# A change to a kernel

A Trainium2 kernel in raw Bass. Each change is traced through the code before it is run; then its result is given, and at the end why.

## The inputs

The reference program's inputs, by name, type and shape:

~~~text
x: float32 [16, 256, 512]
ctx_2048: float32 [16, 256, 512]
L0_attn_wq: float32 [512, 2048]
L0_attn_wk: float32 [512, 2048]
L0_attn_wv: float32 [512, 2048]
L0_attn_wo: float32 [2048, 512]
L0_xattn_gamma: float32 []
L0_ffn_router_w: float32 [512, 16]
L0_ffn_router_b: float32 [16]
L0_ffn_expert_w: float32 [512, 512]
L0_ffn_expert_b: float32 [512]
~~~

## The kernel

This version passes the check below. Parts that the changes do not touch are left out, as marked.

~~~python
import concourse.bass as bass
from concourse import mybir
from contextlib import ExitStack
import numpy as np
F32 = mybir.dt.float32
F32R = mybir.dt.float32r
BF16 = mybir.dt.bfloat16
I32 = mybir.dt.int32
ALU = mybir.AluOpType
ACT = mybir.ActivationFunctionType
AX = mybir.AxisListType
P = 128
B, L, D = 16, 256, 512
TILES = B * L // P
TB = L // P
CB = D // P
# ... lines 17 to 22 left out
XH, XD = 8, 32
XPT = P // XD
# ... lines 25 to 51 left out
def layer_norm_1(nc, x, w_all, xt, cst, wts):
# ... lines 53 to 56 left out
    with ctx:
        def sb(name, shape, dt):
            return ctx.enter_context(nc.sbuf_tensor(name, shape, dt))
        def sem(name):
            return ctx.enter_context(nc.semaphore(name))
# ... lines 62 to 83 left out
        def _(sp):
            def load_x(i):
                sp.dma_start(x_all[:, i * per:(i + 1) * per, :], xv[:, i * per:(i + 1) * per, :]).then_inc(s_x[i], 16)
# ... lines 87 to 89 left out
            load_x(0)
            load_w(0, 0)
            load_w(1, 1)
            for i in range(1, QUARTERS):
                load_x(i)
# ... lines 95 to 129 left out
        def _(dve):
            def stats(t):
                nc.vector.bn_stats(bn[:, t, :], x_all[:, t, :]).then_inc(s_bn, 1)
            def normed(n):
# ... lines 134 to 145 left out
            for i in range(QUARTERS):
# ... lines 147 to 153 left out
                normed(i * per)
                normed(i * per + 1)
                if i + 1 < QUARTERS:
                    dve.wait_ge(s_x[i + 1], 16)
                for n in range(i * per, (i + 1) * per):
                    if n + 2 < (i + 1) * per:
                        normed(n + 2)
# ... lines 161 to 191 left out
def self_attention(nc, x, w_all, rope, xt, x1, mv2, cst, wts):
    ident, identb, mask = cst["ident"], cst["identb"], cst["mask"]
    ctx = ExitStack()
    with ctx:
# ... lines 196 to 199 left out
        def sem(name):
            return ctx.enter_context(nc.semaphore(name))
# ... lines 202 to 226 left out
        s_xi, s_xo = sem("a_xi"), sem("a_xo")
# ... lines 228 to 284 left out
        def _(sp):
# ... lines 286 to 294 left out
            def load_xio(u):
                src = xv if u < PAIRS else x1
                for b in range(2):
                    sp.dma_start(xio[:, b, :, :], src[2 * (u % PAIRS) + b]).then_inc(s_xi, 16)
# ... lines 299 to 306 left out
            for s in range(0, LAST + 1):
                u, k = s // SLOTS, s % SLOTS
                for part in converted(s):
                    load_raw(*part)
# ... lines 311 to 322 left out
        def _(pool):
# ... lines 324 to 336 left out
            for s in range(FIRST, LAST + 1):
                if s - 1 in at and at[s - 1][0] in "QK":
                    turn_add(*at[s - 1])
                for part in converted(s):
                    w_rest(*part)
        @block.tensor
        def _(pe):
# ... lines 344 to 372 left out
            def out_projection(u, i):
# ... lines 374 to 378 left out
                for h in range(HG):
                    for k, (o, w) in enumerate(((ohi, whi), (ohi, wlo), (olo, whi))):
# ... lines 381 to 428 left out
        def _(act):
            def v_evac(u, i):
# ... lines 431 to 457 left out
            for s in range(0, LAST + 1):
                if s - 1 in at and at[s - 1][0] == "V":
                    v_evac(*at[s - 1][1:])
# ... lines 461 to 467 left out
                for part in converted(s):
                    w_round(*part)
        @block.vector
        def _(dve):
# ... lines 472 to 486 left out
            def residual(u, i):
                dve.wait_ge(s_xi, 32 * (u + 1))
                n = number["O", u, i]
                dve.wait_ge(s_blk, n + 1)
                row = xio[:, i // 2, i % 2, :]
                nc.vector.tensor_tensor(row, PJ[n % 3][:, :], row, ALU.add).then_inc(s_x1, 1)
                if u >= UNITS - PAIRS:
                    k = 4 * (u - (UNITS - PAIRS)) + i
                    dve.wait_ge(s_x1, 4 * u + i + 1)
                    nc.vector.bn_stats(bn[:, i, :], row).then_inc(s_bn, 1)
                    dve.wait_ge(s_bn, 2 * k + 1)
                    nc.vector.bn_aggr(mv2[:, k, :], bn[:, i, :]).then_inc(s_bn, 1)
            def maxima(a):
                dve.wait_ge(s_sc, a + 1)
                for t in range(TB):
                    lo, hi = (0, P) if t == 0 else (P, 3 * P)
                    nc.vector.tensor_reduce(nmx[:, a % 4, t:t + 1], SC[a % 2][:, lo:hi], AX.X, ALU.max,
                                            negate=True).then_inc(s_nmx, 1)
            def normalise(a):
                dve.wait_ge(s_exp, 2 * a + 2)
                nc.vector.reciprocal(rinv[:, a % 4, :], rsum[:, a % 4, :]).then_inc(s_ri, 1)
                dve.wait_ge(s_ri, a + 1)
                for t in range(TB):
                    lo, hi = (0, P) if t == 0 else (P, 3 * P)
                    nc.vector.tensor_scalar(pr[:, a % 4, lo:hi], pr[:, a % 4, lo:hi], rinv[:, a % 4, t:t + 1], None,
                                            ALU.mult).then_inc(s_pr, 1)
            def o_rest(u, h):
                dve.wait_ge(s_ohi, HG * u + h + 1)
                nc.vector.tensor_tensor(olo[:, h, :], OB[h % 2][:, :], ohi[:, h, :].bitcast(F32),
                                        ALU.subtract).then_inc(s_olo, 1)
            dve.wait_ge(s_trig, 16)
            for s in range(FIRST, LAST + 1):
                if s - 1 in at:
                    kind, u, i = at[s - 1]
                    if kind in "QK":
                        rope_mul(kind, u, i)
                    elif kind == "O":
                        residual(u, i)
                for ahead, h in REST_AT.get(s % SLOTS, ()):
                    if 0 <= s // SLOTS + ahead < UNITS:
                        o_rest(s // SLOTS + ahead, h)
                if s % 2 == 0 and 0 <= s // 2 < STEPS:
                    maxima(s // 2)
                if s % 2 and 0 <= (s - 1) // 2 < STEPS:
                    normalise((s - 1) // 2)
            dve.wait_ge(s_bn, 2 * TILES)
def cross_attention(nc, x1, ctx_in, gamma, sq, sk, mv2, mv3, x2, cst):
    ident = cst["ident"]
    ctx = ExitStack()
    with ctx:
        def sb(name, shape, dt):
            return ctx.enter_context(nc.sbuf_tensor(name, shape, dt))
        def pb(name):
            return ctx.enter_context(nc.psum_tensor(name, [P, 512], F32))
        def sem(name):
            return ctx.enter_context(nc.semaphore(name))
        PARTS = 3
        KS = PARTS * XD
        KM = KS + 2
        AHEAD = 6
        RING = 5
        STACKS = 3
        STEPS = CB * TILES
        gam = sb("gam", [P, 1], F32)
        tmp = sb("rs_tmp2", [P, 2, TILES], F32)
        rstd = sb("rstd2", [P, TILES], F32)
        shift = sb("shift2", [P, TILES], F32)
        cin = sb("cin", [P, 4, D], F32)
        xn = sb("xn2", [P, D], F32)
        qp = sb("qp", [P, 2, D], F32R)
        kp = sb("kp", [P, 2, D], F32R)
        qst = [sb(f"qst{i}", [P, XPT, D], F32R) for i in range(STACKS)]
        kst = [sb(f"kst{i}", [P, XPT, D], F32R) for i in range(STACKS)]
        vt = sb("vt", [P, 2, CB, P], F32)
        prt = [sb(f"xprt{i}", [P, XPT, D], F32) for i in range(RING)]
        nmx = sb("xnmx", [P, 2, XPT * CB], F32)
        mhi = sb("xmhi", [XPT * CB, P], F32R)
        mlo = sb("xmlo", [XPT * CB, P], F32R)
        ones = sb("xones", [P, XD], F32)
        rq = sb("xrq", [P, CB * XPT], F32)
        rrep = sb("xrrep", [P, CB, P], F32)
        osb = [sb(f"xosb{i}", [P, D], F32) for i in range(2)]
        ssb = sb("xssb", [P, D], F32)
        onm = sb("xonm", [P, D], F32)
        bn = sb("bn3", [P, 6], F32)
        SC = [pb(f"xsc{i}") for i in range(2)]
        ST = [pb(f"xst{i}") for i in range(2)]
        MX = pb("xmx")
        OB = pb("xob")
        SU = pb("xsu")
# ... lines 577 to 583 stand in the diff
        s_qw, s_kw = sem("x_qw"), sem("x_kw")
        s_st = [sem(f"x_st{i}") for i in range(STACKS)]
        s_row = [sem(f"x_row{i}") for i in range(STACKS)]
        s_ones = sem("x_ones")
        s_sc, s_mx = sem("x_sc"), sem("x_mx")
        s_mt, s_mhi, s_mlo = sem("x_mt"), sem("x_mhi"), sem("x_mlo")
        s_vt, s_vte = sem("x_vt"), sem("x_vte")
        s_ts, s_exp = sem("x_ts"), sem("x_exp")
        s_pv, s_add, s_su = sem("x_pv"), sem("x_add"), sem("x_su")
        s_oe, s_se = sem("x_oe"), sem("x_se")
        s_sq, s_ri, s_rr, s_rt = sem("x_sq"), sem("x_ri"), sem("x_rr"), sem("x_rt")
        s_on, s_x2, s_bn = sem("x_on"), sem("x_x2"), sem("x_bn")
        block = ctx.enter_context(nc.Block())
        cv = ctx_in.rearrange("b (t p) d -> (b t) p d", p=P)
        x1v = x1.rearrange("b p t d -> b t p d")
        FIRST, LAST = -4 * CB, CB * (TILES + 2) + 3
        def tile(n):
            return 0 <= n < TILES
# ... lines 602 to 616 stand in the diff
                sp.wait_ge(s_qw, 16 * m + 16)
                sp.wait_ge(s_kw, 16 * m + 16)
                if m >= STACKS:
                    sp.wait_ge(s_ts, 16 * (m - STACKS) + 16)
                qv = sq[m % 2].rearrange("h (j r) d -> h r j d", j=XPT)
                kv = sk[m % 2].rearrange("h (j r) d -> h r j d", j=XPT)
                for c in range(PARTS):
# ... lines 624 to 651 stand in the diff
            def pair_sum(n, k):
                s = CB * n + 2 * k
                a, b = prt[s % RING], prt[(s + 1) % RING]
                pool.wait_ge(s_pv, s + 1)
                for h in range(XPT):
                    pool.wait_ge(s_exp, 4 * (s + 1) + h + 1)
                    nc.gpsimd.tensor_tensor(a[:, h, :], a[:, h, :], b[:, h, :], ALU.add).then_inc(s_add, 1)
            def residual(n):
                pool.wait_ge(s_on, n + 1)
                nc.gpsimd.tensor_tensor(x2[:, n, :], onm[:, :], x2[:, n, :], ALU.add).then_inc(s_x2, 1)
            for i in range(STACKS):
# ... lines 663 to 677 stand in the diff
                m, h = g // CB, g % CB
                if h == 0 and q == 0:
                    pe.wait_ge(s_st[m % STACKS], 16 * 2 * PARTS * (m // STACKS + 1))
                if 4 * g + q >= 2:
                    pe.wait_ge(s_mx, 4 * g + q - 1)
                nc.tensor.matmul(SC[q % 2][:, :], qst[m % STACKS][0:KS, h, q * P:(q + 1) * P],
                                 kst[m % STACKS][0:KS, h, :], start=True, stop=True).then_inc(s_sc, 1)
            def transposed_scores(s, h):
                n, c = s // CB, s % CB
                if c == 0 and h == 0:
                    pe.wait_ge(s_row[n % STACKS], 32 * (n // STACKS + 1))
                if 4 * s + h >= 2:
                    pe.wait_ge(s_exp, 4 * s + h - 1)
                nc.tensor.matmul(ST[h % 2][:, :], kst[n % STACKS][0:KM, h, c * P:(c + 1) * P],
                                 qst[n % STACKS][0:KM, h, :], start=True, stop=True).then_inc(s_ts, 1)
            def weigh(s):
                n, c = s // CB, s % CB
                pe.wait_ge(s_exp, 4 * s + 4)
                pe.wait_ge(s_vte, n + 1)
                if c == 0:
                    pe.wait_ge(s_oe, n)
                for h in range(XPT):
                    rows = slice(XD * h, XD * (h + 1))
                    last = nc.tensor.matmul(OB[rows, :], vt[:, n % 2, c, rows], prt[s % RING][:, h, :],
                                            start=(c == 0), stop=(c == CB - 1))
                last.then_inc(s_pv, 1)
            def sums(n, k):
                pe.wait_ge(s_add, XPT * (2 * n + k + 1))
                if k == 0:
                    pe.wait_ge(s_se, n)
                for h in range(XPT):
                    rows = slice(XD * h, XD * (h + 1))
                    last = nc.tensor.matmul(SU[rows, :], ones[:, :], prt[(CB * n + 2 * k) % RING][:, h, :],
                                            start=(k == 0), stop=(k == 1))
                last.then_inc(s_su, 1)
            def values(n):
                pe.wait_ge(s_ci[n % 4], 16 * (n // 4 + 1))
                if n >= 2:
                    pe.wait_ge(s_ri, n - 1)
                for c in range(CB):
                    last = nc.tensor.transpose(VB[:, c * P:(c + 1) * P], cin[:, n % 4, c * P:(c + 1) * P], ident[:, :])
                last.then_inc(s_vt, 1)
            def max_transposes(n):
                pe.wait_ge(s_mx, 16 * n + 16)
                pe.wait_ge(s_mlo, n)
                nc.tensor.transpose(MX[0:XPT * CB, 0:P], nmx[:, n % 2, :], ident[:, :]).then_inc(s_mt, 1)
            def sums_by_query(n):
                pe.wait_ge(s_se, n + 1)
                pe.wait_ge(s_vte, min(n + 2, TILES))
                pe.wait_ge(s_on, n)
                for q in range(CB):
                    last = nc.tensor.matmul(VB[:, q * XPT:(q + 1) * XPT], ssb[:, q * P:(q + 1) * P], ident[:, 0:P:XD],
                                            start=True, stop=True)
                last.then_inc(s_sq, 1)
            def inverses(n):
                pe.wait_ge(s_rr, n + 1)
                pe.wait_ge(s_vte, min(n + 3, TILES))
                for q in range(CB):
                    last = nc.tensor.transpose(VB[:, q * P:(q + 1) * P], rrep[:, q, :], ident[:, :])
                last.then_inc(s_rt, 1)
            def middle(n, c):
                if c == 0:
                    if tile(n - 1):
                        sums(n - 1, 0)
                    if tile(n):
                        values(n)
                if c == 1 and tile(n - 2):
                    inverses(n - 2)
                if c == 2:
                    if tile(n - 1):
                        sums(n - 1, 1)
                    if tile(n + 1):
                        max_transposes(n + 1)
                if c == 3 and tile(n - 1):
                    sums_by_query(n - 1)
            pe.wait_ge(s_ones, STACKS + 1)
            for s in range(FIRST, LAST):
                for i in range(XPT):
                    if 0 <= s + AHEAD < STEPS:
                        scores(s + AHEAD, i)
                    if 0 <= s < STEPS:
                        transposed_scores(s, i)
                    if i == 1:
                        middle(s // CB, s % CB)
                if 0 <= s - 1 < STEPS:
                    weigh(s - 1)
        @block.scalar
        def _(act):
            rstd_of_all(nc, act, None, rstd, tmp, s_var, s_sqrt, s_step, scale=XSCALE)
# ... lines 767 to 773 stand in the diff
            def q_round(m):
                act.wait_ge(s_qn, m + 1)
                act.wait_ge(s_qw, 16 * m)
                nc.scalar.activation(qp[:, 0, :], xn[:, :], ACT.Copy).then_inc(s_qhi, 1)
            def k_round(m):
                act.wait_ge(s_ci[m % 4], 16 * (m // 4 + 1))
                act.wait_ge(s_kw, 16 * m)
                nc.scalar.activation(kp[:, 0, :], cin[:, m % 4, :], ACT.Copy).then_inc(s_khi, 1)
            def exps(s, h):
                act.wait_ge(s_ts, 4 * s + h + 1)
                if h == 0 and s >= RING:
                    old = s - RING
                    act.wait_ge(s_pv, old + 1)
                    if old % 2 == 0:
                        act.wait_ge(s_su, old // 2 + 1)
                    else:
                        act.wait_ge(s_add, XPT * (old // 2 + 1))
                nc.scalar.activation(prt[s % RING][:, h, :], ST[h % 2][:, :], ACT.Exp).then_inc(s_exp, 1)
            def v_evac(n):
                act.wait_ge(s_vt, n + 1)
                if n >= 2:
                    act.wait_ge(s_pv, CB * (n - 1))
                nc.scalar.activation(vt[:, n % 2, :, :].rearrange("p c n -> p (c n)"), VB[:, :],
                                     ACT.Copy).then_inc(s_vte, 1)
            def output_evac(n):
                act.wait_ge(s_pv, CB * n + CB)
                if n >= 2:
                    act.wait_ge(s_on, n - 1)
                nc.scalar.activation(osb[n % 2][:, :], OB[:, :], ACT.Copy).then_inc(s_oe, 1)
            def sums_evac(n):
                act.wait_ge(s_su, 2 * n + 2)
                act.wait_ge(s_sq, n)
                nc.scalar.activation(ssb[:, :], SU[:, :], ACT.Copy).then_inc(s_se, 1)
            def max_round(n):
                act.wait_ge(s_mt, n + 1)
                if n >= 1:
                    act.wait_ge(s_row[(n - 1) % STACKS], 32 * ((n - 1) // STACKS + 1))
                nc.scalar.activation(mhi[:, :], MX[0:XPT * CB, 0:P], ACT.Copy).then_inc(s_mhi, 1)
            def repeat(n):
                act.wait_ge(s_ri, n + 1)
                act.wait_ge(s_rt, n)
# ... lines 815 to 822 stand in the diff
                    if 0 <= s < STEPS:
                        exps(s, h)
                    for do, d in WORK.get((c, h), ()):
                        if tile(n + d):
                            do(n + d)
        @block.vector
        def _(dve):
            nc.vector.tensor_scalar(tmp[:, 0, :], mv2[:, :, 1], EPS, None, ALU.add).then_inc(s_var, 1)
            dve.wait_ge(s_var, 1)
            rstd_of_all(nc, None, dve, rstd[:, :], tmp, s_var, s_sqrt, s_step, scale=XSCALE)
            nc.vector.scalar_tensor_tensor(shift[:, :], mv2[:, :, 0], -1.0, rstd[:, :], ALU.mult, ALU.mult).then_inc(s_shift, 1)
            def maximum(g, q):
                m, h = g // CB, g % CB
                dve.wait_ge(s_sc, 4 * g + q + 1)
                if h == 0 and q == 0 and m >= 2:
                    dve.wait_ge(s_mt, m - 1)
                k = CB * h + q
                nc.vector.tensor_reduce(nmx[:, m % 2, k:k + 1], SC[q % 2][:, :], AX.X, ALU.max,
                                        negate=True).then_inc(s_mx, 1)
            def max_rest(n):
                dve.wait_ge(s_mhi, n + 1)
                nc.vector.tensor_tensor(mlo[:, :], MX[0:XPT * CB, 0:P], mhi[:, :].bitcast(F32),
                                        ALU.subtract).then_inc(s_mlo, 1)
            def one_over_sums(n):
                dve.wait_ge(s_sq, n + 1)
                dve.wait_ge(s_rr, n)
                nc.vector.reciprocal(rq[:, :], VB[:, 0:CB * XPT]).then_inc(s_ri, 1)
            def output(n):
                dve.wait_ge(s_rt, n + 1)
                dve.wait_ge(s_x2, n)
                nc.vector.tensor_tensor(onm[:, :], osb[n % 2][:, :], VB[:, :], ALU.mult).then_inc(s_on, 1)
            def statistics(n):
                dve.wait_ge(s_x2, n + 1)
                dve.wait_ge(s_bn, 2 * n)
                nc.vector.bn_stats(bn[:, :], x2[:, n, :]).then_inc(s_bn, 1)
            def mean_and_variance(n):
                dve.wait_ge(s_bn, 2 * n + 1)
                nc.vector.bn_aggr(mv3[:, n, :], bn[:, :]).then_inc(s_bn, 1)
            WORK = {(0, 1): ((statistics, -3),), (0, 2): ((mean_and_variance, -3),), (2, 0): ((output, -2),),
                    (2, 2): ((max_rest, 1),), (3, 3): ((one_over_sums, -1),)}
            for s in range(FIRST, LAST):
                n, c = s // CB, s % CB
                for q in range(XPT):
                    if 0 <= s + AHEAD < STEPS:
                        maximum(s + AHEAD, q)
                    for do, d in WORK.get((c, q), ()):
                        if tile(n + d):
                            do(n + d)
            dve.wait_ge(s_bn, 2 * TILES)
def expert_mix(nc, router_w, router_b, expert_w, expert_b, mv3, x2, out, cst):
    ident, tri, ones = cst["ident"], cst["tri"], cst["ones"]
    ctx = ExitStack()
    with ctx:
        def sb(name, shape, dt):
            return ctx.enter_context(nc.sbuf_tensor(name, shape, dt))
        def pb(name):
            return ctx.enter_context(nc.psum_tensor(name, [P, 512], F32))
        def sem(name):
            return ctx.enter_context(nc.semaphore(name))
        TE = TILES * E
        BITS = 30
        PER = TE // 4
        z = sb("z", [P, TILES, D], F32)
        ew = sb("ew", [P, CB, D], F32)
        ewp = [sb(f"ewp{i}", [P, CB, D], F32R) for i in range(2)]
        rw = sb("rw", [P, CB, E], F32)
        rwp = [sb(f"rwp{i}", [P, CB, E], F32R) for i in range(2)]
        eb = sb("eb", [P, D], F32)
        rb = sb("rb", [P, E], F32)
        tmp = sb("rs_tmp3", [P, 2, TILES], F32)
        rstd = sb("rstd3", [P, TILES], F32)
        xn = sb("xn3", [P, 2, D], F32)
        xp = [sb(f"xp{i}", [P, 2, CB * P], F32R) for i in range(2)]
        prob = sb("prob", [P, TILES, E], F32)
        rmax = sb("rmax", [P, TILES], F32)
        rinv = sb("rinv3", [P, TILES], F32)
        bits = sb("bits", [P, 2, E], I32)
        thr = sb("thr", [P, E], I32)
        add = sb("add", [P, E], I32)
        cand = sb("cand", [P, E], I32)
# ... lines 903 to 1005 left out
        def _(act):
# ... lines 1007 to 1010 left out
            def split(n, t, more2):
                act.wait_ge(s_tr, n + 1)
                if not (isinstance(n, int) and n < 2):
                    act.wait_ge(s_lg, n - 1)
                nc.scalar.activation(xp[t][:, 0, :], TR[t][:, :], ACT.Copy).then_inc(s_hi, 1)
                act.wait_ge(s_lo, n + 1)
                nc.scalar.activation(z[:, at(n), :].rearrange("p o d -> p (o d)"), TR[t][:, :],
                                     ACT.Copy).then_inc(s_keep, 1)
            lookahead(act, lambda t: None, split)
# ... lines 1020 to 1052 left out
        def _(dve):
# ... lines 1054 to 1062 left out
            def normed(n, t):
                if not (isinstance(n, int) and n < 2):
                    dve.wait_ge(s_tr, n - 1)
                nc.vector.tensor_scalar(xn[:, t, :], x2[:, at(n), :].rearrange("p o d -> p (o d)"), mv3[:, at(n), 0],
                                        rstd[:, at(n)], ALU.subtract, ALU.mult).then_inc(s_xn, 1)
            def rest(n, t, more2):
                if more2:
                    normed(n + 2, t)
# ... lines 1071 to 1073 left out
            lookahead(dve, lambda t: normed(t, t), rest)
# ... lines 1075 to 1144 left out
            with dve.Fori(0, TILES) as n:
                nc.vector.scalar_tensor_tensor(col(z, n), col(z, n), coef[:, bass.ds(n, 1)], col(x2, n), ALU.mult,
                                               ALU.add).then_inc(s_out, 1)
def decoder_layer(nc, x, ctx_in, w_all, gamma, router_w, router_b, expert_w, expert_b, rope, out):
    xt = nc.dram_tensor("xt_scratch", [B, P, 2, CB, L], F32).ap()
    x1 = nc.dram_tensor("x1_scratch", [B, P, TB, D], F32).ap()
# ... lines 1151 to 1153 left out
    with ctx:
# ... lines 1155 to 1163 left out
            def sem(name):
                return weights.enter_context(nc.semaphore(name))
# ... lines 1166 to 1170 left out
        x2 = sb("x2", [P, TILES, D], F32)
        cross_attention(nc, x1, ctx_in, gamma, sq, sk, mv2, mv3, x2, cst)
        expert_mix(nc, router_w, router_b, expert_w, expert_b, mv3, x2, out, cst)
# ... lines 1174 to 1203 left out
~~~

## The check

Each version is built for the chip and then run in the instruction-level simulator with its race detector on. The run must end, and the outputs must be finite and agree with the reference within bounds. A version can fail by a data race, a semaphore race, a deadlock, NaN or inf, wrong values, a read of memory that it has not written, or a refusal by the build. The simulator fills memory that was never written with NaN and refuses most reads of bytes that still belong to an earlier tile.

## Change 1, to the kernel above

~~~diff
--- before.py
+++ after.py
@@ -577,7 +577,7 @@
         VB = pb("xvb")
         s_shift = sem("x_shift")
         s_gam, s_var, s_sqrt, s_step = sem("x_gam"), sem("x_var"), sem("x_sqrt"), sem("x_step")
-        s_xi = [sem(f"x_xi{i}") for i in range(4)]
+        s_xi = [sem(f"x_xi{i}") for i in range(6)]
         s_ci = [sem(f"x_ci{i}") for i in range(4)]
         s_qn, s_qhi, s_qlo = sem("x_qn"), sem("x_qhi"), sem("x_qlo")
         s_khi, s_klo = sem("x_khi"), sem("x_klo")
@@ -602,15 +602,17 @@
         @block.sync
         def _(sp):
             sp.dma_start(gam[:, :], gamma.rearrange("(a b) -> a b", a=1).broadcast_to([P, 1])).then_inc(s_gam, 16)
-            def load(m):
+            def load_x(m):
+                sp.dma_start(x2[:, m, :], x1v[m // 2, m % 2]).then_inc(s_xi[m % 6], 16)
+            def load_context(m):
                 if m >= 4:
                     sp.wait_ge(s_vt, m - 3)
                     sp.wait_ge(s_klo, m - 3)
-                sp.dma_start(x2[:, m, :], x1v[m // 2, m % 2]).then_inc(s_xi[m % 4], 16)
                 sp.dma_start(cin[:, m % 4, :], cv[m]).then_inc(s_ci[m % 4], 16)
-            def write_parts(m):
+            def write_queries(m):
                 sp.wait_ge(s_qlo, m + 1)
                 sp.dma_start(sq[m % 2].rearrange("h p d -> p h d"), qp[:, :, :].bitcast(F32)).then_inc(s_qw, 16)
+            def write_keys(m):
                 sp.wait_ge(s_klo, m + 1)
                 sp.dma_start(sk[m % 2].rearrange("h p d -> p h d"), kp[:, :, :].bitcast(F32)).then_inc(s_kw, 16)
             def read_stacks(m):
@@ -624,28 +626,28 @@
                     rows = slice(XD * c, XD * (c + 1))
                     sp.dma_start(qst[m % STACKS][rows, :, :].bitcast(F32), qv[c // 2]).then_inc(s_st[m % STACKS], 16)
                     sp.dma_start(kst[m % STACKS][rows, :, :].bitcast(F32), kv[c % 2]).then_inc(s_st[m % STACKS], 16)
-            def max_rows(m):
-                for k, (part, here) in enumerate(((mhi, s_mhi), (mlo, s_mlo))):
-                    sp.wait_ge(here, m + 1)
-                    row = qst[m % STACKS][KS + k:KS + k + 1, :, :].rearrange("o h (q n) -> o (h q) n", n=P)
-                    sp.dma_start(row.bitcast(F32), part[:, :].bitcast(F32)).then_inc(s_row[m % STACKS], 16)
             for m in range(4):
-                load(m)
+                load_x(m)
+                load_context(m)
+            load_x(4)
             for n in range(-3, TILES):
                 if tile(n + 2):
                     read_stacks(n + 2)
-                if tile(n + 1):
-                    max_rows(n + 1)
                 if tile(n + 3):
-                    write_parts(n + 3)
+                    write_queries(n + 3)
+                    write_keys(n + 3)
                 if n >= 0 and tile(n + 4):
-                    load(n + 4)
+                    load_context(n + 4)
+                if n >= 0 and tile(n + 5):
+                    sp.wait_ge(s_qn, n + 2)
+                    load_x(n + 5)
         @block.gpsimd
         def _(pool):
-            def split(m):
+            def q_rest(m):
                 pool.wait_ge(s_qhi, m + 1)
                 nc.gpsimd.tensor_tensor(qp[:, 1, :], xn[:, :], qp[:, 0, :].bitcast(F32),
                                         ALU.subtract).then_inc(s_qlo, 1)
+            def k_rest(m):
                 pool.wait_ge(s_khi, m + 1)
                 nc.gpsimd.tensor_tensor(kp[:, 1, :], cin[:, m % 4, :], kp[:, 0, :].bitcast(F32),
                                         ALU.subtract).then_inc(s_klo, 1)
@@ -663,15 +665,17 @@
                 nc.gpsimd.memset(kst[i][KS:KM, :, :].bitcast(F32), 1.0).then_inc(s_ones, 1)
                 pool.wait_ge(s_ones, i + 1)
             nc.gpsimd.memset(ones[:, :], 1.0).then_inc(s_ones, 1)
-            for n in range(-3, TILES + 2):
+            for n in range(-4, TILES + 2):
                 if tile(n - 1):
                     pair_sum(n - 1, 1)
                 if tile(n + 3):
-                    split(n + 3)
+                    k_rest(n + 3)
                 if tile(n):
                     pair_sum(n, 0)
                 if tile(n - 2):
                     residual(n - 2)
+                if tile(n + 4):
+                    q_rest(n + 4)
         @block.tensor
         def _(pe):
             def scores(g, q):
@@ -767,7 +771,7 @@
             act.wait_ge(s_gam, 16)
             act.wait_ge(s_shift, 1)
             def normed(m):
-                act.wait_ge(s_xi[m % 4], 16 * (m // 4 + 1))
+                act.wait_ge(s_xi[m % 6], 16 * (m // 6 + 1))
                 act.wait_ge(s_qlo, m)
                 nc.scalar.activation(xn[:, :], x2[:, m, :], ACT.Identity, scale=rstd[:, m:m + 1],
                                      bias=shift[:, m:m + 1]).then_inc(s_qn, 1)
@@ -815,8 +819,13 @@
                 nc.scalar.activation(rrep[:, :, :].rearrange("p q (h r) -> p (q h) r", r=XD),
                                      rq[:, :].unsqueeze(2).broadcast_to([P, CB * XPT, XD]), ACT.Copy,
                                      scale=gam[:, 0:1]).then_inc(s_rr, 1)
-            WORK = {(0, 1): ((repeat, -2),), (0, 2): ((v_evac, 0),), (0, 3): ((normed, 3),), (1, 0): ((output_evac, -1),), (1, 1): ((q_round, 3),),
-                    (1, 2): ((k_round, 3),), (2, 2): ((max_round, 1),), (2, 3): ((sums_evac, -1),)}
+            def max_rows(m):
+                for k, (part, here) in enumerate(((mhi, s_mhi), (mlo, s_mlo))):
+                    act.wait_ge(here, m + 1)
+                    row = qst[m % STACKS][KS + k:KS + k + 1, :, :].rearrange("o h (q n) -> o (h q) n", n=P)
+                    act.dma_start(row.bitcast(F32), part[:, :].bitcast(F32)).then_inc(s_row[m % STACKS], 16)
+            WORK = {(0, 0): ((k_round, 3),), (0, 1): ((repeat, -2),), (0, 2): ((v_evac, 0),), (1, 0): ((output_evac, -1),),
+                    (1, 1): ((normed, 4),), (1, 3): ((q_round, 4),), (2, 2): ((max_round, 1),), (2, 3): ((sums_evac, -1),), (3, 0): ((max_rows, 1),)}
             for s in range(FIRST, LAST):
                 n, c = s // CB, s % CB
                 for h in range(XPT):
~~~

### Trace

1. The diff, in order.
- `s_xi` grows from 4 semaphores to 6.
- sync: `load` splits into `load_x` (x2, `s_xi[m % 6]`) and `load_context` (cin slot m%4, `s_ci`, with the old `s_vt`/`s_klo` waits).
- sync: `write_parts` splits into `write_queries` (qp to `sq[m % 2]`, `s_qw`) and `write_keys` (kp to `sk[m % 2]`, `s_kw`).
- sync: `max_rows` leaves the queue, where it stood between `read_stacks(n + 2)` and `write_parts(n + 3)`. x loads run to tile 4 ahead of the loop, then `load_x(n + 5)` follows a wait on `s_qn`.
- gpsimd: `split` becomes `k_rest(n + 3)` and `q_rest(n + 4)`, and the loop starts at -4.
- scalar: `normed` waits on `s_xi[m % 6]`. `k_round` moves to (0,0), `normed`/`q_round` go to offset 4 at (1,1)/(1,3), and `max_rows` is issued from ACT at (3,0).

2. Numbers: CB = 4, TILES = 32, XPT = 4, STACKS = 3, AHEAD = 6. s runs from -16 to 138, so n runs from -4 to 34. `normed` covers m = 0 (n = -4) to 31 (n = 27), `k_round` covers 0 (n = -3) to 31 (n = 28), and `max_rows` covers 0 (n = -1) to 31 (n = 30). Every tile is covered on each engine.

3. Can two loads share one `s_xi`? `load_x(6)` at n = 1 reuses semaphore 0 after `sp.wait_ge(s_qn, n + 2)` = 3, so normed(2) has finished, and normed(0) with it. In a middle trip, n = 10 loads tile 15 on semaphore 3 with `s_qn >= 12`, past tile 9, its previous user. At n = 26 tile 31 waits for 28. The threshold `16 * (m // 6 + 1)` matches. x2 has one slot per tile, so nothing is overwritten.

4. xn and qp: `normed(m)` waits for `s_qlo >= m`, so q_rest(m-1) has read xn, and that followed q_round(m-1). `q_round(m)` waits `s_qw >= 16 * m`, so write_queries(m-1) has drained qp. `q_rest(m)` follows through `s_qhi`. For kp the same holds through `s_kw`, `s_khi` and `s_klo`. cin slot reuse is held by `sp.wait_ge(s_vt, m - 3)` and `sp.wait_ge(s_klo, m - 3)`, which cover its three readers.

5. The moved `max_rows`: it writes partitions 96 and 97 of `qst[m % 3]`, from the scalar queue, which can start a hardware-generated DMA. Does transposed_scores(m-3) still read that slot? At act n = m-1, (3,0), `exps(4(m-1)+3, 0)` has already waited for `s_ts >= 16(m-1)+13`, far past tile m-3. `scores` reads only `0:KS`, rows 0 to 95. `max_round(m+1)` waits for `s_row[m % 3]` before replacing mhi, and mlo follows through `s_mhi`. This use is ordered.

6. Does ACT now block in a circle? At n = -1, (3,0), it waits `s_mlo >= 1`. max_rest(0) on DVE stands at s = -2, q = 2, behind maximum(4, 2), which needs scores of tile 1. Those need read_stacks(1), which needs k_round(1) (act n = -2) and q_round(1) (act n = -3). Both are earlier on ACT. In a middle trip n, the wait needs scores(4n+8, 2), hence read_stacks(n+2), hence k_round(n+2) at n-1, q_round(n+2) at n-2 and `s_ts >= 16n`. All precede it. normed(n+4) needs q_rest(n+3), behind pair_sum(n-1, 0) and residual(n-3), both met by then. No cycle appears.

7. The waits that left sync with `max_rows(n + 1)` were `s_mhi >= n + 2` and `s_mlo >= n + 2`. They implied max_transposes(n+1), hence all scores of tile n+1, hence `pe.wait_ge(s_st[...])` passed for read_stacks(n+1). write_parts(n+3) came next and overwrites `sq[(n+3) % 2]`, the DRAM slot that read_stacks(n+1) reads. What orders `write_queries(m)` after the reads of read_stacks(m-2) now?

8. For m >= 4: read_stacks(m-1), just before it, executes `sp.wait_ge(s_ts, 16 * (m - STACKS) + 16)` with its own m, giving `s_ts >= 16(m-4)+16`. The last of those is transposed_scores(4(m-4)+3, 3). Ahead of it in the PE queue stands scores(4(m-4)+9, 3), which is group 1 of tile m-2, behind that tile's full `s_st` wait. For m = 4 this is scores(9), tile 2: read_stacks(2) has landed. The steady state is therefore ordered, and the same wait covers write_keys.

9. For m = 2, sync at n = -1: read_stacks(1) has no `s_ts` wait, because `if m >= STACKS` is false. The sync waits since read_stacks(0) was issued at n = -2 are:
- `s_qlo >= 2` and `s_klo >= 2` for the writes of tile 1;
- `s_qw >= 32` and `s_kw >= 32` in read_stacks(1);
- `s_qlo >= 3`, then write_queries(2) into `sq[0]`.
None counts read_stacks(0), whose six DMAs increment only `s_st[0]` to 96.

10. Does an indirect chain exist? `s_qlo = 3` comes from pool iteration -2, which holds no pair_sum or residual. q_round(2) runs on ACT at n = -2, (1,3), before any exps (s < 0) and before max_round(0) at n = -1, (2,2). Its waits are `s_qn`, `s_qw >= 32`, and normed's `s_xi[2]` and `s_qlo`. No PE wait on `s_st[0]` enters. The `s_var`/`s_shift` start is earlier still.

11. write_keys(2) needs `s_klo >= 3`. k_round(2) stands at act n = -1, (0,0), also before max_round(0). So `sk[0]` is overwritten without order against read_stacks(0) as well. For m = 3, q_round(3) stands at act n = -1, (1,3), and read_stacks(2) still lacks the `s_ts` wait, so write_queries(3) into `sq[1]` is unordered against read_stacks(1). write_keys(3) is safe: k_round(3) at (0,0) of n = 0 follows exps(0,0), which follows scores(6,0) of tile 1.

12. Could the shared sync queue close step 9? The Trainium skill (DMA: Bandwidth & Descriptors) guarantees an earlier read only within one queue of one SDMA engine, and states that nothing orders DMAs across the 16 engines. The write goes from qp partitions to `h p d` rows, while the reads walk `h (j r) d` from j or r rows, so the same DRAM bytes go through different engines. Only a completion semaphore orders them, and `s_st[0]` is not waited for on this path.

13. Ranking: the first fault is at tile 2, where writes into `sq[0]` and `sk[0]` are unordered with the stack reads of tile 0. Next is tile 3 on `sq[1]`. Missing order is certain in the code, while wrong bytes would depend on timing. Semaphore reuse, liveness and operand placement closed. The forecast is a data race in DRAM scratch; the remaining doubt is how strictly the detector treats DMAs of one queue.

Verdict before the run: it fails with a data race (chance of passing: 13 in 100).

### Result

The version passed the check. It also gave the right result on a Trainium2 chip.

## Why change 1 passed

A near version failed with a semaphore race:

~~~text
SemaphoreRace: SP (I-20323) increments semaphore 150:x_xi0 from 16 to 32 and is not ordered after Activation (I-25624)'s wait for it >= 16, which can be met by SP (I-20315) (incremented it to 16) and also by this update: on hardware the wait may pass after either.
~~~

From that version to this one:

~~~diff
--- before.py
+++ after.py
@@ -578,5 +578,5 @@
         s_shift = sem("x_shift")
         s_gam, s_var, s_sqrt, s_step = sem("x_gam"), sem("x_var"), sem("x_sqrt"), sem("x_step")
-        s_xi = [sem(f"x_xi{i}") for i in range(4)]
+        s_xi = [sem(f"x_xi{i}") for i in range(6)]
         s_ci = [sem(f"x_ci{i}") for i in range(4)]
         s_qn, s_qhi, s_qlo = sem("x_qn"), sem("x_qhi"), sem("x_qlo")
@@ -604,5 +604,5 @@
             sp.dma_start(gam[:, :], gamma.rearrange("(a b) -> a b", a=1).broadcast_to([P, 1])).then_inc(s_gam, 16)
             def load_x(m):
-                sp.dma_start(x2[:, m, :], x1v[m // 2, m % 2]).then_inc(s_xi[m % 4], 16)
+                sp.dma_start(x2[:, m, :], x1v[m // 2, m % 2]).then_inc(s_xi[m % 6], 16)
             def load_context(m):
                 if m >= 4:
@@ -772,5 +772,5 @@
             act.wait_ge(s_shift, 1)
             def normed(m):
-                act.wait_ge(s_xi[m % 4], 16 * (m // 4 + 1))
+                act.wait_ge(s_xi[m % 6], 16 * (m // 6 + 1))
                 act.wait_ge(s_qlo, m)
                 nc.scalar.activation(xn[:, :], x2[:, m, :], ACT.Identity, scale=rstd[:, m:m + 1],
~~~

The place nearest to breaking is the x prefetch. `load_x(4)` is issued before the sync loop without waiting for any `normed`. With `s_xi[m % 4]` it shares semaphore 0 with tile 0, whose reader waits for 16. The near version's message says this: SP raises `x_xi0` from 16 to 32, unordered after Activation's wait for 16. The second increment of that semaphore is `load_x(4)`, and the only wait on it for 16 is in `normed(0)`. With six semaphores, tiles 0 to 5 each have their own. The first reuse, `load_x(6)` at n = 1, follows `sp.wait_ge(s_qn, n + 2)`, which is 3, so `normed(0)` has passed.

The scratch slots also hold. Before `write_queries(2)`, `read_stacks(1)` waits for `s_qw` and `s_kw` at 32. Those counts come from the writes of tile 1, issued on SP after `read_stacks(0)`. The Trainium skill (DMA: Bandwidth & Descriptors) states that each increment is strongly ordered and lands only after every earlier write from its SDMA engine, and that a 128-partition copy uses all 16. So at 32 the data of `read_stacks(0)` has landed, and its reads of `sq[0]` and `sk[0]` are over. That the checker counts order the same way is likely; no message shows it.

The trace in hindsight. Step 9 went wrong with "None counts read_stacks(0)". It listed `s_qw >= 32` and `s_kw >= 32` but took each as evidence about its own DMA only. Step 12 then said that "only a completion semaphore orders them", overlooking that a completion wait was already there. The missing check was issue order: `read_stacks(n + 2)` stands before `write_queries(n + 3)` in each trip. A full count from the later 128-partition write, waited for in the next `read_stacks`, therefore covers the earlier reads on every engine.

Step 11's claims about `sk[0]` and `sq[1]` fall the same way: the 32 on `s_kw` and `s_qw` covers `read_stacks(0)`, and `read_stacks(2)` waits for 48, from writes issued after `read_stacks(1)`. Step 13's "Missing order is certain in the code" is false, and neither named fault is in this version. Step 3 did close semaphore reuse correctly, but it did not name the unguarded `load_x(4)` as the risk that six semaphores remove.

To carry over. When a prefetch is deepened, check that no load reuses a semaphore before the wait on its previous count has passed. When a wait leaves an HWDGE queue, check whether a full-count wait on a later DMA that uses all 16 engines still proves the earlier DMAs landed.
